# A change to a kernel

A Trainium2 kernel in raw Bass. Each change is traced through the code before it is run; then its result is given, and at the end why.

## The inputs

From the reference program:

~~~python
kernel_name = 'mk_macaron_d1_jaxref_r8_7b8864'
_drawn_inputs = setup_inputs
def setup_inputs(seed: int=0):
    np.random.seed(seed)
    _w = jnp.asarray
    def _L0_attn_setup():
        import jax, jax.numpy as jnp
        import numpy as np
        B, S, E, H, G = (2, 256, 256, 16, 4)
        D = E // H
        key = jax.random.key(seed)
        ks = jax.random.split(key, 7)
        scale = 1.0 / np.sqrt(E)
        x = jax.random.normal(ks[0], (B, S, E), dtype=jnp.float32)
        Wq = jax.random.normal(ks[1], (H, E, D), dtype=jnp.float32) * scale
        bq = jax.random.normal(ks[2], (H, D), dtype=jnp.float32) * 0.02
        Wk = jax.random.normal(ks[3], (G, E, D), dtype=jnp.float32) * scale
        bk = jax.random.normal(ks[4], (G, D), dtype=jnp.float32) * 0.02
        Wv = jax.random.normal(ks[5], (G, E, D), dtype=jnp.float32) * scale
        bv = jax.random.normal(ks[6], (G, D), dtype=jnp.float32) * 0.02
        return {'x': x, 'Wq': Wq, 'bq': bq, 'Wk': Wk, 'bk': bk, 'Wv': Wv, 'bv': bv}
    _L0_attn_in = _L0_attn_setup()
    def _L0_ffn_setup():
        import jax, jax.numpy as jnp
        import numpy as np
        H, I, E = (256, 512, 8)
        B, S = (2, 256)
        key = jax.random.key(seed)
        ks = jax.random.split(key, 5)
        scale = 0.02
        return {'hidden_states': jax.random.normal(ks[0], (B, S, H), dtype=jnp.float32), 'router_w': jax.random.normal(ks[1], (H, E), dtype=jnp.float32) * scale, 'gate_w': jax.random.normal(ks[2], (E, H, I), dtype=jnp.float32) * scale, 'up_w': jax.random.normal(ks[3], (E, H, I), dtype=jnp.float32) * scale, 'down_w': jax.random.normal(ks[4], (E, I, H), dtype=jnp.float32) * scale}
    _L0_ffn_in = _L0_ffn_setup()
    _d = {'L0_attn_x': _L0_attn_in['x'], 'L0_attn_Wq': _L0_attn_in['Wq'], 'L0_attn_bq': _L0_attn_in['bq'], 'L0_attn_Wk': _L0_attn_in['Wk'], 'L0_attn_bk': _L0_attn_in['bk'], 'L0_attn_Wv': _L0_attn_in['Wv'], 'L0_attn_bv': _L0_attn_in['bv'], 'L0_ffn_router_w': _L0_ffn_in['router_w'], 'L0_ffn_gate_w': _L0_ffn_in['gate_w'], 'L0_ffn_up_w': _L0_ffn_in['up_w'], 'L0_ffn_down_w': _L0_ffn_in['down_w']}
    _x0 = _d['L0_attn_x']
    _d['L0_attn_x'] = jax.random.normal(jax.random.fold_in(jax.random.key(seed), 1), (8, 256, 256), dtype=_x0.dtype)
    del _x0
    return _d
def setup_inputs(seed=0):
    import zlib
    import numpy as np
    out = dict(_drawn_inputs(seed))
    spreads = {}
    factors = {'L0_attn_bq': 8.0,
     'L0_attn_bk': 8.0,
     'L0_ffn_router_w': 4.376,
     'L0_ffn_gate_w': 4.08,
     'L0_ffn_up_w': 4.045,
     'L0_ffn_down_w': 4.043}
    for name, (base, spread) in spreads.items():
        noise = np.random.default_rng([zlib.crc32(name.encode()), seed]).standard_normal(out[name].shape)
        drawn = base * np.exp(spread * noise) if base else spread * noise
        out[name] = jnp.asarray(drawn.astype(out[name].dtype))
    for name, factor in factors.items():
        out[name] = (out[name] * factor).astype(out[name].dtype)
    return out
~~~

## The kernel

This version passes the check below. Parts that the changes do not touch are left out, as marked.

~~~python
from contextlib import ExitStack
import concourse.bass as bass
import numpy as np
from concourse import mybir
F32 = mybir.dt.float32
BF16 = mybir.dt.bfloat16
I32 = mybir.dt.int32
ALU = mybir.AluOpType
ACT = mybir.ActivationFunctionType
AX = mybir.AxisListType
P = 128
B, S, H = 8, 256, 256
T = B * S
NT = T // P
C = H // P
TB = S // P
NE, I = 8, 512
IC = I // P
BA = 5
TA = TB * BA
NO = 14
# ... lines 22 to 25 left out
NSB = NE + NO
NS = 2 * NE + NO
WE = 3 * C * I
NH, NG, D = 16, 4, 16
HG = NH // NG
PAD = 2 * T
EPS = 1e-5
RSQRT_MAGIC = float(0x5F3759DF)
NEG = -1e30
Q_PART = (0, 0, 0, 2, 1, 1)
K_PART = (2, 1, 0, 0, 0, 1)
KROWS = len(Q_PART) * D
# ... lines 38 to 48 stand in the diff
CONST_N = sum(CONST.values())
CONSTB = {"identb": P, "before": P, "ones": P, "iota": P, "toks": NT * 2, "mask": HG * P}
# ... lines 51 to 55 left out
def tile_of(p):
    return p if p < MIX or p >= NP else 2 * NE if p == MIX else p - 1
# ... lines 58 to 61 left out
def constants():
# ... lines 63 to 76 left out
    toks = np.zeros((P, NT, 2))
# ... lines 78 to 86 left out
def macaron(nc, x, wq, bq, wkv, bk, bv, router, wall, constf, constb, onerow,
            out):
    with ExitStack() as ctx:
        def sb(name, shape, dt=F32):
            return ctx.enter_context(nc.sbuf_tensor(name, shape, dt))
        def sem(name):
            return ctx.enter_context(nc.semaphore(name))
        def dram(name, shape, dt=F32):
# ... lines 95 to 100 stand in the diff
        wr = sb("wr", [P, C, NE])
        wrc = sb("wrc", [P, C, NE])
# ... lines 103 to 110 left out
        mv = sb("mv", [P, NT, 2])
        ve = sb("ve", [P, NT])
        hv = sb("hv", [P, NT], I32)
        rs = sb("rs", [P, NT], I32)
# ... lines 115 to 126 stand in the diff
        pos = sb("pos", [P, NT])
        gone = sb("gone", [P, TA])
# ... lines 129 to 142 left out
        rb = sb("rb", [P, NT], BF16)
        J = sb("J", [P, NT, NSB], BF16)
# ... lines 145 to 155 stand in the diff
                  ("xnT", (2, C, S)), ("PT", (2, 3 * 512)))
        area = sb("area", [P, full + sum(int(np.prod(d)) for _, d in shapes)])
# ... lines 158 to 179 left out
        xs, used = part(used, 2, H)
# ... lines 181 to 183 left out
        xg, used = part((QB - 1) * NH * S // 2, XG, H)
# ... lines 185 to 197 left out
        J1 = PTf[:, 0:NT * NV * NSB // 2].bitcast(BF16).rearrange("p (t k j) -> p t k j", t=NT, k=NV)
        OT = sb("OT", [P, 2, S])
        rc = sb("rc", [P, TB, HG])
        at = sb("at", [P, TB, HG * D])
        bank = [ctx.enter_context(nc.psum_tensor(f"bank{i}", [P, 512], F32)) for i in range(8)]
# ... lines 203 to 205 left out
        def cstb(name):
            return cb[:, CONSTB_AT[name]:CONSTB_AT[name] + CONSTB[name]]
        ident, identb = cst("ident"), cstb("identb")
        rsf = rs[:].bitcast(F32)
# ... lines 210 to 213 left out
        s_zero = sem("s_zero")
# ... lines 215 to 223 left out
        s_rs = [sem(f"s_rs{k}") for k in range(3)]
# ... lines 225 to 235 left out
        s_ex = [sem(f"s_ex{l}") for l in range(2)]
        s_oh = [sem(f"s_oh{l}") for l in range(2)]
        s_ra = [sem(f"s_ra{l}") for l in range(2)]
        s_ja = [sem(f"s_ja{l}") for l in range(2)]
# ... lines 240 to 243 left out
        s_jb = [sem(f"s_jb{l}") for l in range(2)]
# ... lines 245 to 247 left out
        f_g = [[sem(f"f_g{l}_{i}") for i in range(XG)] for l in range(2)]
# ... lines 249 to 281 left out
        a_o = sem("a_o")
        a_os = sem("a_os")
# ... lines 284 to 289 stand in the diff
        def tiles(k, i):
            b0, b1 = LN_GROUPS[k][i]
# ... lines 292 to 297 left out
        def ln_stats(k, i, seen):
            t0, t1 = tiles(k, i)
            nc.vector.wait_ge(dve, seen[0])
            for t in range(t0, t1):
                nc.vector.bn_aggr(mv[:, t, :], bn[:, t, :]).then_inc(dve, 1)
# ... lines 303 to 307 left out
            nc.vector.tensor_scalar(rs[:, t0:t1], hv[:, t0:t1], -1.0, RSQRT_MAGIC,
                                    ALU.mult, ALU.add).then_inc(s_st[k], 1)
        def link(ins, seen):
            seen[0] += 1
            ins.then_inc(dve, 1)
            nc.vector.wait_ge(dve, seen[0])
        def mark(ins, seen):
            seen[0] += 1
            ins.then_inc(dve, 1)
# ... lines 317 to 320 left out
        def newton(v, r, n, done, seen, steps=range(3)):
            for step in steps:
# ... lines 323 to 328 left out
                else:
                    last.then_inc(done, 1)
        def newton_dve(v, r, n, done, seen, beside=()):
# ... lines 332 to 348 left out
            last.then_inc(done, 1)
        def ln_newton(k, i, seen, eng=nc.gpsimd):
            t0, t1 = tiles(k, i)
            v, r, n = ve[:, t0:t1], rsf[:, t0:t1], nw[:, t0:t1]
            eng.wait_ge(s_st[k], i + 1)
            if eng is nc.gpsimd:
                newton(v, r, n, s_rs[k], seen)
                return
            beside = [lambda t=t: ln_sums(k, t, seen) for t in range(*tiles(k, i + 1))]
            newton_dve(v, r, n, s_rs[k], seen, beside)
# ... lines 359 to 368 stand in the diff
            nc.vector.wait_ge(s_x[b + 5], 32)
# ... lines 370 to 377 stand in the diff
            for t in round_tiles(b):
                mark(nc.vector.bn_aggr(mv[:, t, :], bn[:, t, :]), seen)
        def round_eps(b, seen):
            nc.vector.wait_ge(dve, seen[0])
            mark(nc.vector.tensor_scalar(of_round(ve[:], b), of_round(mv[:, :, 1], b), EPS, None, ALU.add), seen)
        def round_half(b, seen):
            nc.vector.wait_ge(dve, seen[0])
            mark(nc.vector.tensor_scalar(of_round(hv[:], b), of_round(ve[:].bitcast(I32), b), 1, None,
                                         ALU.arith_shift_right), seen)
        def round_guess(b, seen):
            nc.vector.wait_ge(dve, seen[0])
# ... lines 389 to 398 stand in the diff
            round_stats_done(b, seen)
            round_aggr(b, seen)
            round_eps(b, seen)
            round_half(b, seen)
            round_guess(b, seen)
        def ln_apply(b, eng=nc.vector, which=range(TB)):
            done, n = (s_rs[1], 1 + (b >= 1) + (b >= 4)) if b < 5 else (s_rs[2], b - 4)
            eng.wait_ge(done, n)
            if b >= 2:
                eng.wait_ge(s_xp[1], b - 1)
                eng.wait_ge(s_xn, TB * b)
            for i in which:
                t = TB * b + i
                eng.tensor_scalar(xn[:, b % 2, i, :], xt[:, t, :], mv[:, t, 0:1], rsf[:, t:t + 1],
                                  ALU.subtract, ALU.mult).then_inc(s_xn, 1)
        def ln_transpose(k, b, ps):
            if k == 0:
                nc.tensor.wait_ge(s_x[b], 16)
            elif k == 1:
                nc.tensor.wait_ge(s_xn, TB * (b + 1))
            else:
                nc.tensor.wait_ge(a_x3, NG * (b + 1))
            src = xn[:, b % 2] if k == 1 else xt[:, TB * b:TB * b + TB]
            o = ps[:].rearrange("p (c s) -> p c s", c=C)
            for i in range(TB):
                for c in range(C):
                    last = nc.tensor.transpose(o[:, c, i * P:(i + 1) * P],
                                               src[:, i, c * P:(c + 1) * P], ident)
            last.then_inc(s_xp[k], 1)
        def ln_evacuate(k, b, ps):
            nc.scalar.wait_ge(s_xp[k], b + 1)
            dst = xnT[:, b % 2] if k < 2 else xnrT[:]
            nc.scalar.copy(dst, ps[:].rearrange("p (c s) -> p c s", c=C)).then_inc(s_xs[k], 1)
# ... lines 432 to 438 left out
        def centre_dve():
            v = nc.vector
            v.wait_ge(s_wc, 1)
            v.tensor_tensor(wrc[:], wr[:], bank[5][:, 0:NE].unsqueeze(1).to_broadcast([P, C, NE]),
                            ALU.subtract).then_inc(s_wc, 1)
# ... lines 444 to 457 left out
        def logits_turn(phase):
            pe = nc.tensor
            t0, t1 = PHASE_TILES[phase]
            pe.wait_ge(s_lt, t1 // TB)
            for t in range(t0, t1):
                last = pe.transpose(bank[4][:, t * NE:(t + 1) * NE], lgT[:, t * P:(t + 1) * P], ident[0:NE, 0:NE])
            last.then_inc(s_lp[0], t1 // TB - t0 // TB)
# ... lines 465 to 472 left out
        def logits_copy(b, ps):
            a = nc.scalar
            a.wait_ge(s_lp[1], b + 1)
            a.copy(lg[:, TB * b:TB * b + TB], ps[:, 0:TB * NE].rearrange("p (t e) -> p t e", e=NE)).then_inc(s_ls, 1)
        def route_scale(l, phase):
            v = nc.vector
            t0, t1 = PHASE_TILES[phase]
            if l == 0:
                v.wait_ge(s_lp[0], t1 // TB)
                v.wait_ge(s_rs[0], phase + 1)
# ... lines 483 to 489 stand in the diff
        def route_exp(l, phase):
            a = nc.scalar
            t0, t1 = PHASE_TILES[phase]
            a.wait_ge(s_sg[l], phase + 1)
            a.activation(sg[:, t0:t1], sg[:, t0:t1], ACT.Exp, scale=-1.0).then_inc(s_ex[l], 1)
        def rows_written(eng, phase):
            if phase == 0:
                eng.wait_ge(s_rowa, 16 * BA)
            else:
                eng.wait_ge(s_rowb, 16 * (B - BA))
        def write_rows(eng, b):
# ... lines 501 to 538 stand in the diff
            link(v.tensor_tensor(rg[:, 0:TA], ranks[:, 0:TA * NE].rearrange("p (t e) -> p t e", e=NE),
                                 oh[:, 0:TA], ALU.mult), seen)
            link(v.tensor_reduce(pa[:], rg[:, 0:TA], AX.X, ALU.max), seen)
            mark(v.tensor_copy(rk[:, 0:TA], ranks[:, 0:TA * NE].rearrange("p (t e) -> p t e", e=NE)), seen)
            h = TA // 2
            for t in (0, h):
                v.tensor_tensor(R1[:, t:t + h, :], cstb("iota").unsqueeze(1).to_broadcast([P, h, P]),
                                pa[:, t:t + h].unsqueeze(2).to_broadcast([P, h, P]),
                                ALU.is_equal).then_inc(s_ja[l], 1)
        def slots(l, phase, seen, ps):
            v = nc.vector
# ... lines 550 to 567 stand in the diff
            v.wait_ge(dve, seen[0])
            mark(v.tensor_tensor(na[:, 1, :], ranks[:, P + NE:P + 2 * NE], na[:, 0, :], ALU.add), seen)
            mark(v.tensor_tensor(rk[:, TA:NT], ranks[:, TA * NE:P].rearrange("p (t e) -> p t e", e=NE),
                                 na[:, 0, :].unsqueeze(1).to_broadcast([P, NT - TA, NE]), ALU.add), seen)
            link(v.tensor_scalar(bt[:, 3, :], na[:, 0, :], float(P), None, ALU.min), seen)
            link(v.tensor_tensor(rem[:, 0, :], na[:, 1, :], bt[:, 3, :], ALU.subtract), seen)
            mark(v.tensor_tensor(bt[:, 2, :], cst("base"), bt[:, 3, :], ALU.subtract), seen)
            lower = cst("lower").rearrange("p (e f) -> p e f", e=NE)
            link(v.tensor_scalar(no[:], rem[:, 0, :], float(P), float(SUB - 1 - P), ALU.max, ALU.add), seen)
            link(v.tensor_scalar(no[:], no[:], SUB.bit_length() - 1, None, ALU.arith_shift_right), seen)
            link(v.tensor_tensor(lw[:], no[:].unsqueeze(1).to_broadcast([P, NE, NE]), lower, ALU.mult), seen)
# ... lines 579 to 585 left out
            link(v.scalar_tensor_tensor(out=rem[:, 1, :], in0=bt[:, 5, :], scalar=-float(SUB), in1=rem[:, 0, :],
                                        op0=ALU.mult, op1=ALU.add), seen)
            link(v.tensor_scalar(tl[:], rem[:, 1, :], float(P), -1.0, ALU.max, ALU.add), seen)
            link(v.tensor_scalar(tl[:], tl[:], P.bit_length() - 1, None, ALU.arith_shift_right), seen)
            mark(v.scalar_tensor_tensor(out=bt[:, 6, :], in0=bt[:, 5, :], scalar=float(SUB), in1=cst("end"),
                                        op0=ALU.mult, op1=ALU.add), seen)
            mark(v.tensor_tensor(bt[:, 7, :], bt[:, 5, :], bt[:, 0, :], ALU.add), seen)
            link(v.tensor_tensor(lw[:], tl[:].unsqueeze(1).to_broadcast([P, NE, NE]), lower, ALU.mult), seen)
            mark(v.tensor_scalar(bt[:, 7, :], bt[:, 7, :], -float(SUB), float(P), ALU.mult, ALU.add), seen)
            link(v.tensor_reduce(bt[:, 8, :], lw[:], AX.X, ALU.add), seen)
# ... lines 596 to 601 stand in the diff
            link(v.tensor_tensor(rg[:], rk[:], by_expert(cst("end")), ALU.is_ge), seen)
            mark(v.tensor_tensor(sg[:], rk[:], by_expert(bt[:, 6, :]), ALU.is_ge), seen)
            link(v.tensor_tensor(rg[:], rg[:], by_expert(bt[:, 3, :]), ALU.mult), seen)
            link(v.tensor_tensor(rg[:], rg[:], rk[:], ALU.add), seen)
            link(v.tensor_tensor(sg[:], sg[:], by_expert(bt[:, 7, :]), ALU.mult), seen)
            link(v.tensor_tensor(rg[:], rg[:], sg[:], ALU.add), seen)
            link(v.tensor_tensor(rg[:], rg[:], oh[:], ALU.mult), seen)
            mark(v.tensor_scalar(gone[:], pa[:], float(P), -float(P * NS), ALU.is_lt, ALU.mult), seen)
            link(v.tensor_reduce(pos[:], rg[:], AX.X, ALU.add), seen)
            link(v.tensor_tensor(pos[:, 0:TA], pos[:, 0:TA], gone[:], ALU.add), seen)
# ... lines 612 to 616 left out
        def rest_onehots(l):
            v = nc.vector
            v.tensor_tensor(J[:], jt[:].unsqueeze(2).to_broadcast([P, NT, NSB]),
                            cst("srow")[:, 0:NSB].unsqueeze(1).to_broadcast([P, NT, NSB]),
                            ALU.is_equal).then_inc(s_jj[l], 1)
            h = NT // 2
            for t in (0, h):
                v.tensor_tensor(R1[:, t:t + h, :], cstb("iota").unsqueeze(1).to_broadcast([P, h, P]),
                                rb[:, t:t + h].unsqueeze(2).to_broadcast([P, h, P]),
                                ALU.is_equal).then_inc(s_jb[l], 1)
# ... lines 627 to 637 stand in the diff
                                 cst("srow")[:, 0:NQ].unsqueeze(2).to_broadcast([P, NQ, NE]), ALU.is_le), seen)
            link(v.tensor_reduce(ef4[:, 0, :], eq4[:], AX.X, ALU.add), seen)
            link(v.tensor_scalar(ef4[:, 1, :], ef4[:, 0, :], float(NE - 1), float(P), ALU.min, ALU.mult), seen)
            v.tensor_scalar(widx[:], ef4[:, 1, :], cst("prow"), None, ALU.add).then_inc(s_us[l], 1)
            n = NO - 1
            link(v.tensor_tensor(eg[:], bt[0:1, 4, :].unsqueeze(1).to_broadcast([1, n, NE]),
                                 cst("srow")[0:1, 0:n].unsqueeze(2).to_broadcast([1, n, NE]), ALU.is_le), seen)
            link(v.tensor_reduce(ef[:, 0, :], eg[:], AX.X, ALU.add), seen)
            link(v.tensor_scalar(ef[:, 1, :], ef[:, 0, :], float(NE - 1), float(WE), ALU.min, ALU.mult), seen)
            v.tensor_copy(eoff[:, 0:n], ef[:, 1, :]).then_inc(s_us[l], 1)
            v.tensor_copy(eoff[:, n:n + 1], bt[0:1, 4, NE - 1:NE]).then_inc(s_us[l], 1)
        def warm(n=WARM, ps=bank[3]):
            for i in range(n):
                nc.tensor.matmul(ps[:], identb, cstb("mask"), start=True, stop=True)
        def first_ranks_pe(l, ranks, counts):
            pe = nc.tensor
            pe.wait_ge(s_oh[l], 1)
# ... lines 655 to 658 left out
            for s in range(1, TA):
                last = pe.matmul(ranks[:, s * NE:n], cstb("ones"), o2[:, 0:n - s * NE],
                                 start=False, stop=(s == TA - 1))
            last.then_inc(s_ra[l], 1)
        def first_counts_pe(ps):
            for t in range(TA):
                nc.tensor.matmul(ps[:, NV * NE:NV * NE + NE], cstb("ones"), oh[:, t, :],
                                 start=(t == 0), stop=(t == TA - 1))
        def first_slots_pe(l, ps):
            pe = nc.tensor
            for t in range(TA):
                if t == 0:
                    pe.wait_ge(s_ja[l], 2)
                if t == TA // 2:
                    pe.wait_ge(s_ja[l], 3)
                last = pe.matmul(ps[:, 0:NV * NE], R1[:, t, :], V1[:, t].rearrange("p k e -> p (k e)"),
                                 start=(t == 0), stop=(t == TA - 1))
            last.then_inc(s_sa[l], 1)
        def rest_ranks_pe(l, ranks):
            pe = nc.tensor
            pe.wait_ge(s_oh[l], 2)
            n = (NT - TA) * NE
            o2 = oh[:].rearrange("p t e -> p (t e)")[:, TA * NE:]
            pe.matmul(ranks[:, TA * NE:P], cstb("before"), o2, start=True, stop=False)
            for s in range(1, NT - TA):
                pe.matmul(ranks[:, TA * NE + s * NE:P], cstb("ones"), o2[:, 0:n - s * NE],
                          start=False, stop=(s == NT - TA - 1))
            for t in range(TA, NT):
                last = pe.matmul(ranks[:, P + NE:P + 2 * NE], cstb("ones"), oh[:, t, :],
                                 start=(t == TA), stop=(t == NT - 1))
# ... lines 689 to 697 stand in the diff
        def tiles_over(eng, l):
            eng.wait_ge(s_us[l], 3)
            return eng.value_load(eoff[0:1, NO - 1:NO], min_val=0, max_val=NO - 1)
        def gather_from(table, dst, j, done):
            nc.gpsimd.indirect_dma_start(
                dst, None, table, bass.IndirectOffsetOnAxis(ap=gidx[:, bass.ds(j, 1)], axis=0)).then_inc(done, 16)
        def gather(l, j):
# ... lines 705 to 711 stand in the diff
                ffn_out[l], bass.IndirectOffsetOnAxis(ap=sidx[:, bass.ds(t, 1)], axis=0),
                ob[:, j % OB, :], None, bounds_check=T - 1, oob_is_err=False).then_inc(f_s[l][j % OB], 16)
# ... lines 714 to 716 left out
        def scattered(l, n):
            p = nc.gpsimd
# ... lines 719 to 725 stand in the diff
            scatter(l, j - 1)
            if j == 2 * NE + NO:
# ... lines 728 to 735 left out
        def ffn_pool(l, seen):
            p = nc.gpsimd
# ... lines 738 to 748 stand in the diff
                if j == FIRST_B:
# ... lines 750 to 755 stand in the diff
                    gather(l, j + XG - 1)
                if STAGE <= j < STAGE + NQ:
# ... lines 758 to 783 left out
        def ffn_gate_up(l, j, off):
# ... lines 785 to 789 left out
            for m, done in ((0, f_gp), (1, f_up)):
                ps = bank[2 * m + j % 2]
# ... lines 792 to 807 left out
                last.then_inc(done[l], 1)
# ... lines 809 to 846 left out
        def ffn_pe(l):
            pe = nc.tensor
            offs = [(tile_of(j) % NE) * WE for j in range(NP)]
# ... lines 850 to 856 stand in the diff
                if j == MIX:
                    pe.wait_ge(s_sw, 16 * NQ * (l + 1))
                if j == MIX + 1:
                    ffn_transpose_hidden(l, MIX)
                ffn_gate_up(l, j, offs[j])
# ... lines 862 to 875 stand in the diff
            further_pe(l, NP, used, offs[NP - 1])
        def ffn_act(l):
# ... lines 878 to 904 left out
                        copy_hidden(n - 1)
# ... lines 906 to 930 stand in the diff
                if n >= OB:
# ... lines 932 to 938 stand in the diff
                v.wait_ge(f_up[l], n + 1)
                if not mixed(n):
                    if n >= 2:
                        v.wait_ge(f_y[l], n - 1)
                    out = hT[:, n % 2].rearrange("p i s -> p (i s)")
                else:
                    if mixed_before(n) >= 2:
                        v.wait_ge(f_hp[l], mixed_before(n) - 1)
                    out = hh[:, n % 2, :]
                v.tensor_tensor(out, sil[:, n % 2, :], bank[2 + n % 2][:], ALU.mult).then_inc(f_h[l], 1)
            def further(n, used):
# ... lines 950 to 952 left out
                with v.If(used > n - NP):
                    normalise(n)
                    hidden(n)
# ... lines 956 to 959 left out
            for j in range(NP):
                if j == 0:
# ... lines 962 to 986 stand in the diff
            if 0 in halves:
                pe.wait_ge(s_xs[1], b + 1)
            for m in halves:
                for c in range(C):
                    last = pe.matmul(ps[:, m * S:(m + 1) * S], wq_s[:, c, m * P:(m + 1) * P],
# ... lines 992 to 994 left out
        def a_proj_kv(b, ps=bank[6]):
# ... lines 996 to 999 left out
        def a_vt_act(b, ps=bank[6]):
# ... lines 1001 to 1004 left out
            a.copy(vT[NG * D:P], ps[NG * D:P, 0:S]).then_inc(a_vt, 1)
        def a_vt_pe(b, ps=bank[6]):
# ... lines 1007 to 1012 left out
        def a_split_act(b, ps=bank[7]):
# ... lines 1014 to 1035 left out
        def a_split_dve(b, ps=bank[6]):
            a_split_k(b, ps)
            a_split_v(b, ps)
        def a_split_k(b, ps=bank[6]):
# ... lines 1040 to 1043 left out
            v.tensor_scalar(k32[:], ps[0:NG * D, 0:S], bk_s[:], None, ALU.add).then_inc(a_k32, 1)
        def a_split_v(b, ps=bank[6]):
            v = nc.vector
            v.wait_ge(a_vp, b + 1)
            v.tensor_tensor(V[:, b % VB, :, :, 0:D],
                            ps[:, S:S + TB * NG * D].rearrange("p (t g d) -> p t g d", t=TB, g=NG),
                            bv_s[:].rearrange("p (g d) -> p g d", g=NG).unsqueeze(1).to_broadcast([P, TB, NG, D]),
                            ALU.add).then_inc(a_v, 1)
        def a_split_dve2(b, v=nc.vector):
# ... lines 1053 to 1055 left out
            v.tensor_tensor(qr[:], q32[:], qp[:, b % 2, 0], ALU.subtract).then_inc(a_qr, 1)
            v.wait_ge(a_qh, 2 * b + 2)
            v.tensor_tensor(kr[:], k32[:], kp[:, b % 2, 0], ALU.subtract).then_inc(a_qr, 1)
        def a_split_dve3(b, v=nc.vector):
            v.wait_ge(a_qm, 2 * b + 1)
            v.tensor_tensor(qp[:, b % 2, 2], qr[:], qp[:, b % 2, 1], ALU.subtract).then_inc(a_ql, 1)
            v.wait_ge(a_qm, 2 * b + 2)
            v.tensor_tensor(kp[:, b % 2, 2], kr[:], kp[:, b % 2, 1], ALU.subtract).then_inc(a_ql, 1)
        def a_stack(sp, b, parts=range(3)):
            r = b % QB
            if b >= QB and 0 in parts:
                sp.wait_ge(a_st, 3 * NG * (b - QB + 1))
            for part in parts:
                ready = (a_qh, a_qm, a_ql)[part]
                sp.wait_ge(ready, 2 * b + 1)
# ... lines 1071 to 1074 left out
                sp.wait_ge(ready, 2 * b + 2)
                third = kp[:, b % 2, part]
                for k in [k for k, q in enumerate(K_PART) if q == part]:
                    sp.dma_start(Ks[k * D:k * D + D, r].rearrange("d g s -> d (g s)"), third).then_inc(a_qs[r], 16)
        def stacks_written(b):
            return 16 * (len(Q_PART) + len(K_PART)) * (b // QB + 1)
        def a_max_row(sp, b):
            r = b % QB
            sp.wait_ge(a_ms, b + 1)
            sp.dma_start(Qs[KROWS:KROWS + 1, r].rearrange("o h s -> o (h s)"), mT[:]).then_inc(a_mq[r], 16)
# ... lines 1085 to 1107 left out
        def a_max_dve(m, u):
# ... lines 1109 to 1113 left out
            if u == 0:
                v.tensor_reduce(mxa[:, b % 2, 0, HG * g:HG * g + HG],
                                o[:].rearrange("p (h k) -> p h k", h=HG), AX.X, ALU.max).then_inc(a_am, 1)
            else:
                h0 = HG * g + 2 * (u - 1)
                v.tensor_reduce(mxa[:, b % 2, 1, h0:h0 + 2],
                                o[:].rearrange("p (h k) -> p h k", h=2), AX.X, ALU.max).then_inc(a_am, 1)
        def a_neg_dve(b):
# ... lines 1122 to 1125 left out
            v.tensor_scalar(nmx[:], mxa[:, b % 2], -1.0, None, ALU.mult).then_inc(a_nm, 1)
# ... lines 1127 to 1193 left out
        def a_heads_pe(n):
            pe = nc.tensor
            pe.wait_ge(a_os, n + 1)
            if n > LATE:
                pe.wait_ge(a_x3, n - 1)
            elif n == LATE:
                pe.wait_ge(a_am, 3 * NG * B)
            elif n >= 1:
                pe.wait_ge(a_x3, n)
# ... lines 1203 to 1214 left out
        def a_heads_add(n, seen):
            b, g = divmod(n, NG)
            nc.vector.wait_ge(dve, seen[0])
            xs = xt[:, TB * b:TB * b + TB, HG * D * g:HG * D * (g + 1)]
            nc.vector.tensor_tensor(xs, xs, at[:], ALU.add).then_inc(a_x3, 1)
# ... lines 1220 to 1223 left out
        def _(sp):
            for b in range(B):
                sp.dma_start(xt[:, TB * b:TB * b + TB, :],
                             x[S * b:S * b + S, :].rearrange("(t p) f -> p t f", p=P)).then_inc(s_x[b], 16)
            def load_expert(e):
                n = WE // 3
                for m in range(3):
                    sp.dma_start(W[:, e * WE + m * n:e * WE + (m + 1) * n],
# ... lines 1232 to 1237 stand in the diff
            for dst, src in ((wq_s[:], wq.rearrange("(c p) e -> p c e", p=P)),
                             (wkv_s[:], wkv.rearrange("(c p) e -> p c e", p=P)),
                             (bq_s[:], bq), (bk_s[:], bk), (bv_s[:], bv)):
                sp.dma_start(dst, src).then_inc(s_aw, 16)
            sp.wait_ge(s_fin[0], 1)
            for b in range(B):
                sp.dma_start(xt[:, TB * b:TB * b + TB, :],
                             x2d[S * b:S * b + S, :].rearrange("(t p) f -> p t f", p=P)).then_inc(s_x[b], 16)
            sp.dma_start(Ks[KROWS:KROWS + 1].rearrange("o r g s -> o (r g s)"), onerow).then_inc(s_one, 16)
            a_stack(sp, 0)
            a_stack(sp, 1)
            a_stack(sp, 2, (0, 1))
            a_max_row(sp, 0)
            a_stack(sp, 2, (2,))
            for b in range(B):
                if b + 1 < B:
# ... lines 1254 to 1259 stand in the diff
            nc.gpsimd.memset(V[:], 0.0).then_inc(s_const, 1)
            p.wait_ge(s_const, 1)
# ... lines 1262 to 1273 left out
            for n in range(NG * B):
# ... lines 1275 to 1281 left out
                if g == 3 and b < B - 3:
                    round_newton(b, seen)
                if n == LATE - 2:
# ... lines 1285 to 1290 stand in the diff
            a.dma_start(cf[:], constf).then_inc(s_cf, 16)
            a.dma_start(wr[:], router.rearrange("(c p) e -> p c e", p=P)).then_inc(s_wr, 16)
            a.dma_start(cb[:], constb).then_inc(s_cb, 16)
            for b in range(BA + 1):
                if b >= 2:
                    a.wait_ge(s_lr, b - 1)
                ln_evacuate(0, b, bank[6 + b % 2])
# ... lines 1298 to 1316 left out
            for n in range(NG * B):
# ... lines 1318 to 1336 left out
                if g == 3 and b >= 1:
                    logits_copy(b - 1, bank[6])
                if n == LATE:
                    route_exp(1, 0)
                if g == 3 and b + 4 < B:
                    ln_evacuate(1, b + 4, bank[6])
            write_rows(a, B - 1)
            ffn_act(1)
        @block.vector
# ... lines 1346 to 1351 stand in the diff
                if t == 1:
                    centre_dve()
# ... lines 1354 to 1358 left out
            route_choice(0, 0, seen)
# ... lines 1360 to 1391 left out
            for n in range(NG * B):
# ... lines 1393 to 1429 left out
                    round_guess(b, seen)
                if n == LATE:
# ... lines 1432 to 1447 stand in the diff
                a_heads_add(n, seen)
            ffn_dve(1, seen)
        @block.tensor
        def _(pe):
            pe.wait_ge(s_zero, 1)
            for i in range(WARM):
                pe.matmul(bank[3][:], R1[:, 0, :], R1[:, 0:4, :].rearrange("p t r -> p (t r)"), start=True, stop=True)
# ... lines 1455 to 1513 left out
            for n in range(NG * B):
# ... lines 1515 to 1544 left out
                if g == 0 and b + 3 < B:
                    if n >= 2:
                        pe.wait_ge(a_x3, n - 1)
# ... lines 1548 to 1596 left out
~~~

## The check

Each version is built for the chip and then run in the instruction-level simulator with its race detector on. The run must end, and the outputs must be finite and agree with the reference within bounds. A version can fail by a data race, a semaphore race, a deadlock, NaN or inf, wrong values, a read of memory that it has not written, or a refusal by the build. The simulator fills memory that was never written with NaN and refuses most reads of bytes that still belong to an earlier tile.

## Change 1, to the kernel above

~~~diff
--- before.py
+++ after.py
@@ -38,11 +38,12 @@
 EARLY = 3
 WARM = 10
 PHASE_TILES = ((0, TA), (TA, NT))
-NV = 11
+NV = 2
 XG, OB, QB, VB = NE, 4, 3, 4
 FIRST_B = 5
 STAGE = 8
-SIDE = (0, 3)
+SIDE = (0, 2)
+FINAL = B - 1
 LATE = NH // 4 * B - 7
 CONST = {"ident": P, "desc": NE, "lower": NE * NE, "srow": NSB, "base": NE, "end": NE, "over": NE, "prow": 1}
 CONST_AT = dict(zip(CONST, np.cumsum([0] + list(CONST.values())[:-1]).tolist()))
@@ -95,6 +96,7 @@
             return nc.dram_tensor(name, shape, dt).ap()
         rows = dram("rows", (T, H))
         x2d = dram("x2d", (T, H))
+        stats = [dram(f"stats{l}", (T, 4)) for l in range(2)]
         ffn_out = [x2d, out]
         W = sb("W", [P, NE * WE])
         xnrT = sb("xnrT", [P, C, S])
@@ -115,12 +117,11 @@
         nw = sb("nw", [P, NT])
         lg = sb("lg", [P, NT, NE])
         sg = sb("sg", [P, NT, NE])
-        pay = sb("pay", [P, NT, 3])
+        pay = sb("pay", [P, NT, 4])
+        mx = sb("mx", [P, NT])
         eq = sb("eq", [P, NT, NE])
         pm = sb("pm", [P, NT])
         oh = sb("oh", [P, NT, NE], BF16)
-        pr = sb("pr", [P, NT, 3])
-        vals = sb("vals", [P, NT, NV], BF16)
         rk = sb("rk", [P, NT, NE])
         rg = sb("rg", [P, NT, NE])
         pa = sb("pa", [P, TA], BF16)
@@ -145,11 +146,10 @@
         R1 = sb("R1", [P, NT, P], BF16)
         JV = sb("JV", [P, 2 * 3 * S], BF16)
         V1 = JV[:, 0:TA * NV * NE].rearrange("p (t k e) -> p t k e", t=TA, k=NV)
-        sl = sb("sl", [P, NV, NSB])
         tf = sb("tf", [P, NSB])
         sidx = sb("sidx", [P, NS], I32)
         gidx = sb("gidx", [P, NS], I32)
-        ms = sb("ms", [P, 3, NS])
+        ms = sb("ms", [P, NS, 4])
         half = QB * NH * S // 2
         full = QB * (NH + NG) * S // 2
         shapes = (("xt", (NT, H)), ("q32", (2, S)), ("qr", (2, S)), ("qp", (2, 3, S)), ("xn", (2, TB, H)),
@@ -284,6 +284,8 @@
         a_ot = sem("a_ot")
         a_x3 = sem("a_x3")
         s_sw = sem("s_sw")
+        s_py = sem("s_py")
+        s_pt = sem("s_pt")
         s_fin = [sem(f"s_fin{l}") for l in range(2)]
         block = ctx.enter_context(nc.Block())
         LN_GROUPS = (((0, BA), (BA, B)), ((0, 1), (1, 4), (4, 5)))
@@ -359,10 +361,14 @@
         def of_round(a, b):
             a = a.rearrange("p (b t) -> p b t", t=TB)
             lo, hi = max(b - 1, 0), b + 5
+            if b == FINAL:
+                return a[:, B - 2:B]
             if b == 0:
                 return a[:, hi:hi + 1]
             return a[:, lo:hi + 1:hi - lo] if hi < B else a[:, lo:lo + 1]
         def round_tiles(b):
+            if b == FINAL:
+                return range(TB * (B - 2), NT)
             return ([TB * (b - 1) + i for i in range(TB)] if b >= 1 else []) + \
                    ([TB * (b + 5) + i for i in range(TB)] if b + 5 < B else [])
         def round_stats_next(b, seen):
@@ -370,8 +376,8 @@
             for t in range(TB * (b + 5), TB * (b + 6)):
                 mark(nc.vector.bn_stats(bn[:, t, :], xt[:, t, :]), seen)
         def round_stats_done(b, seen):
-            nc.vector.wait_ge(a_x3, NG * b)
-            for t in range(TB * (b - 1), TB * b):
+            nc.vector.wait_ge(a_x3, NG * B if b == FINAL else NG * b)
+            for t in range(TB * (b - 1), NT if b == FINAL else TB * b):
                 mark(nc.vector.bn_stats(bn[:, t, :], xt[:, t, :]), seen)
         def round_aggr(b, seen):
             nc.vector.wait_ge(dve, seen[0])
@@ -389,10 +395,10 @@
             nc.vector.tensor_scalar(of_round(rs[:], b), of_round(hv[:], b), -1.0, RSQRT_MAGIC,
                                     ALU.mult, ALU.add).then_inc(s_st[2], 1)
         def round_last(seen):
-            round_stats(B, seen)
-            round_newton(B, seen)
+            round_stats(FINAL, seen)
+            round_newton(FINAL, seen)
         def round_newton(b, seen, *part):
-            eng, steps = (nc.vector, newton_dve) if b == B else (nc.gpsimd, newton)
+            eng, steps = (nc.vector, newton_dve) if b == FINAL else (nc.gpsimd, newton)
             eng.wait_ge(s_st[2], b + 1)
             steps(of_round(ve[:], b), of_round(rsf, b), of_round(nw[:], b), s_rs[2], seen, *part)
         def round_stats(b, seen):
@@ -483,7 +489,7 @@
                 raw = bank[4][:, t0 * NE:t1 * NE].rearrange("p (t e) -> p t e", e=NE)
             else:
                 v.wait_ge(s_ls, t1 // TB)
-                v.wait_ge(s_rs[2], t1 // TB + 1)
+                v.wait_ge(s_rs[2], (t1 // TB + 1, FINAL + 1)[phase])
                 raw = lg[:, t0:t1]
             v.tensor_tensor(sg[:, t0:t1], raw, rsf[:, t0:t1].unsqueeze(2).to_broadcast([P, t1 - t0, NE]),
                             ALU.mult).then_inc(s_sg[l], 1)
@@ -501,38 +507,35 @@
             eng.wait_ge(a_x3, NG * (b + 1))
             eng.dma_start(rows[S * b:S * b + S, :].rearrange("(t p) f -> p t f", p=P),
                           xt[:, TB * b:TB * b + TB, :]).then_inc(s_rowa if b < BA else s_rowb, 16)
-        def route_choice(l, phase, seen, parts=(0, 1, 2)):
+        def route_choice(l, phase, seen):
             v = nc.vector
             t0, t1 = PHASE_TILES[phase]
             n = t1 - t0
-            sgt, eqt, pmt, payt, prt, valst = (a[:, t0:t1] for a in (sg, eq, pm, pay, pr, vals))
-            mxt = payt[:, :, 0]
+            sgt, eqt, pmt, payt, mxt = (a[:, t0:t1] for a in (sg, eq, pm, pay, mx))
             desc = cst("desc").unsqueeze(1).to_broadcast([P, n, NE])
-            if 0 in parts:
-                mark(v.tensor_copy(payt[:, :, 1], mv[:, t0:t1, 0]), seen)
-                mark(v.tensor_copy(payt[:, :, 2], rsf[:, t0:t1]), seen)
-                v.wait_ge(s_ex[l], phase + 1)
-                link(v.tensor_scalar(sgt, sgt, 1.0, None, ALU.add), seen)
-                link(v.reciprocal(sgt, sgt), seen)
-                link(v.tensor_reduce(mxt, sgt, AX.X, ALU.max), seen)
-            if 1 in parts:
-                link(v.tensor_tensor(eqt, sgt, mxt.unsqueeze(2).to_broadcast([P, n, NE]), ALU.is_equal), seen)
-                link(v.tensor_tensor(eqt, eqt, desc, ALU.mult), seen)
-                link(v.tensor_reduce(pmt, eqt, AX.X, ALU.max), seen)
-                v.tensor_tensor(oh[:, t0:t1], desc, pmt.unsqueeze(2).to_broadcast([P, n, NE]),
-                                ALU.is_equal).then_inc(s_oh[l], 1)
-            if 2 in parts:
-                mark(v.tensor_copy(valst[:, :, 0:2], cstb("toks").rearrange("p (t k) -> p t k", k=2)[:, t0:t1]), seen)
-                link(v.tensor_copy(valst[:, :, 2:5], payt), seen)
-                link(v.tensor_tensor(prt, payt, valst[:, :, 2:5], ALU.subtract), seen)
-                link(v.tensor_copy(valst[:, :, 5:8], prt), seen)
-                mark(v.tensor_tensor(valst[:, :, 8:11], prt, valst[:, :, 5:8], ALU.subtract), seen)
+            mark(v.tensor_copy(payt[:, :, 1], mv[:, t0:t1, 0]), seen)
+            mark(v.tensor_copy(payt[:, :, 2], rsf[:, t0:t1]), seen)
+            v.wait_ge(s_ex[l], phase + 1)
+            link(v.tensor_scalar(sgt, sgt, 1.0, None, ALU.add), seen)
+            link(v.reciprocal(sgt, sgt), seen)
+            link(v.tensor_reduce(mxt, sgt, AX.X, ALU.max), seen)
+            v.tensor_scalar(payt[:, :, 0], mxt, 0.5, None, ALU.mult).then_inc(s_py, 1)
+            link(v.tensor_tensor(eqt, sgt, mxt.unsqueeze(2).to_broadcast([P, n, NE]), ALU.is_equal), seen)
+            link(v.tensor_tensor(eqt, eqt, desc, ALU.mult), seen)
+            link(v.tensor_reduce(pmt, eqt, AX.X, ALU.max), seen)
+            v.tensor_tensor(oh[:, t0:t1], desc, pmt.unsqueeze(2).to_broadcast([P, n, NE]),
+                            ALU.is_equal).then_inc(s_oh[l], 1)
+        def write_stats(eng, l, phase):
+            t0, t1 = PHASE_TILES[phase]
+            eng.wait_ge(s_py, 2 * l + phase + 1)
+            eng.dma_start(stats[l][P * t0:P * t1, :].rearrange("(t p) k -> p t k", p=P),
+                          pay[:, t0:t1, :]).then_inc(s_pt, 16)
+        toks = cstb("toks").rearrange("p (t k) -> p t k", k=NV)
         def first_values(l, seen):
             v = nc.vector
-            v.wait_ge(dve, seen[0])
             v.wait_ge(s_oh[l], 1)
             v.tensor_tensor(V1, oh[:, 0:TA].unsqueeze(2).to_broadcast([P, TA, NV, NE]),
-                            vals[:, 0:TA].unsqueeze(3).to_broadcast([P, TA, NV, NE]), ALU.mult).then_inc(s_ja[l], 1)
+                            toks[:, 0:TA].unsqueeze(3).to_broadcast([P, TA, NV, NE]), ALU.mult).then_inc(s_ja[l], 1)
         def first_ranks(l, seen, ranks):
             v = nc.vector
             v.wait_ge(s_ra[l], 1)
@@ -550,18 +553,13 @@
             j0, n = ((0, NE), (NE, NSB))[phase]
             done = (s_ia, s_ib)[phase][l]
             v.wait_ge((s_sa, s_sb)[phase][l], 1)
-            link(v.tensor_copy(sl[:, :, 0:n], ps[:, 0:NV * n].rearrange("p (k j) -> p k j", k=NV)), seen)
-            link(v.scalar_tensor_tensor(out=tf[:, 0:n], in0=sl[:, 0, 0:n], scalar=float(PAD), in1=sl[:, 1, 0:n],
+            link(v.scalar_tensor_tensor(out=tf[:, 0:n], in0=ps[:, 0:n], scalar=float(PAD), in1=ps[:, n:2 * n],
                                         op0=ALU.add, op1=ALU.add), seen)
             v.tensor_scalar(gidx[:, j0:j0 + n], tf[:, 0:n], float((TA * P, T)[phase] - 1), None,
                             ALU.min).then_inc(done, 1)
             v.tensor_copy(sidx[:, j0:j0 + n], tf[:, 0:n]).then_inc(done, 1)
-            msj = ms[:, :, j0:j0 + n]
-            link(v.tensor_tensor(msj, sl[:, 2:5, 0:n], sl[:, 5:8, 0:n], ALU.add), seen)
-            link(v.tensor_tensor(msj, msj, sl[:, 8:11, 0:n], ALU.add), seen)
             if phase == 0:
                 mark(v.tensor_copy(na[:, 0, :], ps[:, NV * NE:NV * NE + NE]), seen)
-            link(v.tensor_scalar(msj[:, 0], msj[:, 0], 0.5, None, ALU.mult), seen)
         def rest_places(l, seen, ranks):
             v = nc.vector
             v.wait_ge(s_nb[l], 1)
@@ -596,6 +594,8 @@
             mark(v.tensor_tensor(bt[:, 4, :], bt[:, 8, :], tl[:], ALU.add), seen)
             link(v.scalar_tensor_tensor(out=bt[:, 7, :], in0=bt[:, 8, :], scalar=float(P), in1=bt[:, 7, :],
                                         op0=ALU.mult, op1=ALU.add), seen)
+        def rest_positions(l, seen):
+            v = nc.vector
             def by_expert(a):
                 return a.unsqueeze(1).to_broadcast([P, NT, NE])
             link(v.tensor_tensor(rk[:], rk[:], by_expert(bt[:, 2, :]), ALU.add), seen)
@@ -627,11 +627,8 @@
         def rest_values(l):
             v = nc.vector
             v.wait_ge(s_jj[l], 1)
-            h = NT // 2
-            for t in (0, h):
-                v.tensor_tensor(J1[:, t:t + h], J[:, t:t + h].unsqueeze(2).to_broadcast([P, h, NV, NSB]),
-                                vals[:, t:t + h].unsqueeze(3).to_broadcast([P, h, NV, NSB]),
-                                ALU.mult).then_inc(s_jb[l], 1)
+            v.tensor_tensor(J1, J[:].unsqueeze(2).to_broadcast([P, NT, NV, NSB]),
+                            toks.unsqueeze(3).to_broadcast([P, NT, NV, NSB]), ALU.mult).then_inc(s_jb[l], 1)
         def rest_experts(l, seen):
             v = nc.vector
             link(v.tensor_tensor(eq4[:], bt[:, 1, :].unsqueeze(1).to_broadcast([P, NQ, NE]),
@@ -689,9 +686,8 @@
             last.then_inc(s_nb[l], 1)
         def rest_slots_pe(l, ps):
             pe = nc.tensor
+            pe.wait_ge(s_jb[l], 3)
             for t in range(NT):
-                if t % (NT // 2) == 0:
-                    pe.wait_ge(s_jb[l], 3 + t // (NT // 2))
                 last = pe.matmul(ps[:, 0:NV * NSB], R1[:, t, :], J1[:, t].rearrange("p k j -> p (k j)"),
                                  start=(t == 0), stop=(t == NT - 1))
             last.then_inc(s_sb[l], 1)
@@ -705,7 +701,9 @@
             table = (x, rows)[l]
             if l == 1 and j < NE:
                 table = rows[0:TA * P]
-            gather_from(table, xg[:, j % XG, :], tile_of(j), f_g[l][j % XG])
+            t = tile_of(j)
+            gather_from(table, xg[:, j % XG, :], t, f_g[l][j % XG])
+            gather_from(stats[l][0:TA * P] if j < NE else stats[l], ms[:, t, :], t, f_g[l][j % XG])
         def scatter(l, j):
             t = tile_of(j)
             nc.gpsimd.indirect_dma_start(
@@ -719,7 +717,7 @@
             for j in range(n - OB, n):
                 p.wait_ge(f_s[l][j % OB], 16 * (j // OB + 1))
             if n < 2 * NE + NO:
-                p.wait_ge(f_g[l][n % XG], 16 * (n // XG + 1))
+                p.wait_ge(f_g[l][n % XG], 32 * (n // XG + 1))
         def further_pool(l, j, used):
             p = nc.gpsimd
             p.wait_ge(f_o[l], j)
@@ -738,11 +736,9 @@
             p.wait_ge(s_ia[l], 2)
             if l == 1:
                 rows_written(p, 0)
+            p.wait_ge(s_pt, 32 * l + 16)
             for j in range(XG):
                 gather(l, j)
-            if l == 1:
-                round_newton(B - 2, seen)
-                round_newton(B - 1, seen)
             for j in range(1, NP):
                 p.wait_ge(f_o[l], j)
                 scatter(l, j - 1)
@@ -750,6 +746,7 @@
                     p.wait_ge(s_ib[l], 2)
                     if l == 1:
                         rows_written(p, 1)
+                    p.wait_ge(s_pt, 32 * l + 32)
                     for n in range(NE, FIRST_B + XG - 1):
                         gather(l, n)
                 if FIRST_B <= j and j + XG - 1 <= NP:
@@ -850,7 +847,10 @@
             for j in range(NP):
                 if j == 0:
                     ffn_transpose(l, 0)
-                    warm(3)
+                    if l == 0:
+                        warm(3)
+                    else:
+                        ln_transpose(2, B - 1, bank[4])
                 if l == 0 and j < NE:
                     pe.wait_ge(s_w[j], 48)
                     pe.nop().then_inc(s_pace, 1)
@@ -862,14 +862,12 @@
                 if j + 1 < NP:
                     ffn_transpose(l, j + 1)
                 if l == 1 and j == 0:
-                    ln_transpose(2, B - 1, bank[4])
-                if l == 1 and j == 1:
                     logits(B - 1, bank[7])
                 if j == SIDE[l]:
                     rest_ranks_pe(l, bank[7])
                 if j >= 1:
                     ffn_down(l, j - 1, offs[j - 1])
-                if j == SIDE[l] + 2:
+                if j == SIDE[l] + 3:
                     rest_slots_pe(l, bank[4])
                 if j == MIX - 2:
                     used = tiles_over(pe, l)
@@ -906,25 +904,26 @@
             for j in range(NP):
                 if j == 0:
                     copy_tile(0)
+                    if l == 1:
+                        ln_evacuate(2, B - 1, bank[4])
                 if j == MIX + 1:
                     copy_hidden(MIX)
                 gate(j)
                 if j + 1 < NP:
                     copy_tile(j + 1)
                 if l == 1 and j == 0:
-                    ln_evacuate(2, B - 1, bank[4])
+                    logits_copy(B - 1, bank[7])
                 if l == 1 and j == 1:
-                    logits_copy(B - 1, bank[7])
                     route_exp(1, 1)
             further(NP, tiles_over(a, l))
         def ffn_dve(l, seen):
             v = nc.vector
             def normalise(n):
-                v.wait_ge(f_g[l][n % XG], 16 * (n // XG + 1))
+                v.wait_ge(f_g[l][n % XG], 32 * (n // XG + 1))
                 if n >= 2:
                     v.wait_ge(f_xp[l], n - 1)
                 t = tile_of(n)
-                v.tensor_scalar(xs[:, n % 2, :], xg[:, n % XG, :], ms[:, 1, t:t + 1], ms[:, 2, t:t + 1],
+                v.tensor_scalar(xs[:, n % 2, :], xg[:, n % XG, :], ms[:, t, 1:2], ms[:, t, 2:3],
                                 ALU.subtract, ALU.mult).then_inc(f_xl[l], 1)
             def finish(n):
                 v.wait_ge(f_y[l], n + 1)
@@ -932,7 +931,7 @@
                     v.wait_ge(f_s[l][n % OB], 16 * (n // OB))
                 t = tile_of(n)
                 v.scalar_tensor_tensor(out=ob[:, n % OB, :], in0=bank[6][:, 0:H],
-                                       scalar=ms[:, 0, t:t + 1], in1=xg[:, n % XG, :],
+                                       scalar=ms[:, t, 0:1], in1=xg[:, n % XG, :],
                                        op0=ALU.mult, op1=ALU.add).then_inc(f_o[l], 1)
             def hidden(n):
                 v.wait_ge(f_si[l], n + 1)
@@ -962,25 +961,26 @@
                     normalise(0)
                 if j + 1 < NP:
                     normalise(j + 1)
-                hidden(j)
                 if l == 1 and j == 0:
                     round_last(seen)
                 if l == 1 and j == 1:
                     route_scale(1, 1)
-                if l == 1 and j == 2:
+                hidden(j)
+                if l == 1 and j == 1:
                     route_choice(1, 1, seen)
                 if j == SIDE[l]:
                     rest_places(l, seen, bank[7])
                 if j == SIDE[l] + 1:
+                    rest_positions(l, seen)
+                if j == SIDE[l] + 2:
                     rest_onehots(l)
-                if j == SIDE[l] + 2:
                     rest_values(l)
-                if j == SIDE[l] + 3:
-                    rest_experts(l, seen)
                 if j >= 1:
                     finish(j - 1)
-                if j == SIDE[l] + 2:
+                if j == SIDE[l] + 3:
                     slots(l, 1, seen, bank[4])
+                if j == SIDE[l] + 4:
+                    rest_experts(l, seen)
             further(NP, tiles_over(v, l))
         def a_proj_q(b, ps=bank[7], halves=(0, 1)):
             pe = nc.tensor
@@ -1232,6 +1232,8 @@
                                  wall[e * P:(e + 1) * P, m * n:(m + 1) * n]).then_inc(s_w[e], 16)
             for e in range(EARLY):
                 load_expert(e)
+            write_stats(sp, 0, 0)
+            write_stats(sp, 0, 1)
             for e in range(EARLY, NE):
                 sp.wait_ge(s_pace, e - EARLY + 1)
                 load_expert(e)
@@ -1254,6 +1256,8 @@
                     a_max_row(sp, b + 1)
                 if b + 3 < B:
                     a_stack(sp, b + 3)
+            write_stats(sp, 1, 0)
+            write_stats(sp, 1, 1)
         @block.gpsimd
         def _(p):
             seen = [0]
@@ -1285,6 +1289,8 @@
                     round_newton(B - 3, seen, (0, 1))
                 if n == LATE - 1:
                     round_newton(B - 3, seen, (2,))
+                if LATE + 2 <= n < LATE + 5:
+                    round_newton(B - 2, seen, (n - LATE - 2,))
             ffn_pool(1, seen)
         @block.scalar
         def _(a):
@@ -1346,6 +1352,7 @@
         def _(v):
             seen = [0]
             v.memset(R1[:, 0:4, :], 0.0).then_inc(s_zero, 1)
+            v.memset(pay[:], 0.0).then_inc(s_zero, 1)
             v.memset(avg, 1.0 / H).then_inc(s_avg, 1)
             for t in range(*tiles(0, 0)):
                 ln_sums(0, t, seen)
@@ -1432,16 +1439,13 @@
                     route_scale(1, 0)
                     round_stats(B - 2, seen)
                 if n == LATE + 1:
-                    route_choice(1, 0, seen, (0, 1))
+                    route_choice(1, 0, seen)
                 if n == LATE + 2:
-                    route_choice(1, 0, seen, (2,))
                     first_values(1, seen)
                 if n == LATE + 3:
                     first_ranks(1, seen, bank[4])
                 if n == LATE + 5:
                     slots(1, 0, seen, bank[4][:, P:])
-                if n == LATE + 6:
-                    round_stats(B - 1, seen)
             for n in (NG * B - 2, NG * B - 1):
                 a_heads_sum(n, seen)
                 a_heads_div(n, seen)
~~~

### Trace

1. Hunks in order.
- Constants: `NV` 11→2, `SIDE` (0,3)→(0,2), `FINAL = B - 1` = 7.
- New DRAM `stats[l]` (T,4). `pay` widens to 4, `mx` is new, `pr`, `vals` and `sl` go, and `ms` becomes [P, NS, 4].
- New semaphores `s_py`, `s_pt`.
- Last norm round: `FINAL` covers batches 6 and 7 in one round; `route_scale` waits for 8.
- `route_choice` loses its parts; new `write_stats`; `first_values` multiplies by `toks`.
- `slots` reads `ps` directly for both operands.
- `rest_positions` is split off; `rest_values` becomes one instruction.
- `gather` issues two indirect DMAs, so `f_g` waits become 32 per use.
- `ffn_pool` waits on `s_pt`; PE, ACT and DVE turns move within `ffn_*`.
- SP issues `write_stats` (0,0), (0,1) after three experts, and (1,0), (1,1) at its end. Pool runs round 6 at n = 27..29. DVE zeroes `pay`.

2. Constants and views. `V1` takes TA*NV*NE = 10*2*8 = 160 elements, far below JV's 1536. `J1` takes 16*2*22/2 = 352 words of `PTf`. PSUM use falls to 44 columns in phase 1, and to 16 plus 8 in phase 0. All shrink; `stats` is DRAM. Shapes agree: `toks` has k = 2 = NV.

3. Does the norm round merge lose a count? `s_st[2]` gets one increment per round 0..7, and the `FINAL` newton waits 8. `s_rs[2]` gets seven increments from Pool (rounds 0..6) and one from DVE, and `route_scale(1, 1)` waits `FINAL + 1` = 8, the whole sum. Phase 0 waits 5+1 = 6, rounds 0..5, when DVE has not yet issued its own. Round 6 covers batch 5 (`lo` = 5, `hi` = 11); round 7 covers `a[:, 6:8]` and tiles 12..15 after `a_x3` ≥ 32. Batches 5, 6, 7 are all covered.

4. Does the moved work hang layer 1? PE at j=0: transpose(0), `ln_transpose(2, 7, bank[4])`, gate/up(0), transpose(1), `logits(7)`. ACT: copy(0), evacuate, gate(0), copy(1), `logits_copy`. DVE: normalise(0), (1), `round_last`, hidden(0). At j=1 DVE normalises 2, then `route_scale` waits `s_ls` 8, which ACT reaches at its j=0. DVE's `route_choice` waits `s_ex[1]` 2; ACT issues `route_exp` after copy(2), whose input normalise(2) precedes. At j=2 `rest_ranks_pe` needs `s_oh` 2, already issued at j=1. At j=4 `rest_values` gives `s_jb` 3; PE uses it at j=5 after `ffn_down(4)`, and DVE's `slots` follows `finish(4)`, so Pool's j=5 turn gets both `f_o` ≥ 5 and `s_ib`. `normalise(8)` at j=7 is served by that turn. No cycle in the printed lines.

5. Is `bank[4]` free at the earlier `ln_transpose`? It waits `a_x3` ≥ 32; DVE's phase 0 `slots` at n = 30 precedes the last `a_heads_add` on the same queue. The order holds.

6. `pay` contents. Columns 1, 2 are copied under `mark`, then `link` waits for the count that includes them, then the 0.5 multiply into column 0 increments `s_py`. Column 3 comes from the memset. A DMA after `s_py` therefore sees all four. Rewriting `pay` in layer 1 against layer 0's DMA read: DVE waited on `f_g[0]` for gathers that Pool issued after `s_pt` ≥ 32, so the reads are over. The extra `s_zero` increment comes second on DVE, after the R1 memset that PE's `s_zero` ≥ 1 wants.

7. `gather` counts. Both DMAs of one tile increment the same `f_g[l][j % XG]`, and every printed waiter asks for 32*(n//XG+1), the full total; a slot's next gather comes after `f_o`. No partial threshold exists there. `gidx` is clamped to TA*P - 1 in phase 0, so `stats[l][0:TA * P]` is never left.

8. New operands in `slots`: `in0=ps[:, 0:n]`, `in1=ps[:, n:2 * n]`. Before, `sl` was copied to SBUF first. Is that legal? The Trainium skill's page "PSUM — Partial Sum Buffer" states that a VectorE instruction may take at most one tensor input from PSUM, and that with two, the second reads as zeros without an error. So `tf` loses the k = 1 part of the token number. This is a real fault: wrong token indices where that behaviour is followed, or a refusal where a builder enforces it. The skill names no build error for it, so a refusal is possible but not shown.

9. `s_pt` in layer 0. Writers on SP: `write_stats(sp, 0, 0)` waits `s_py` ≥ 1 and issues a DMA with +16; `write_stats(sp, 0, 1)` waits `s_py` ≥ 2 and issues another +16 on the same semaphore, with no wait for the first to finish. Reader on Pool: `p.wait_ge(s_pt, 32 * l + 16)` = 16, then eight gathers from `stats[0][0:TA * P]`. Can the second DMA be in flight before Pool passes 16? It needs only `s_py` = 2, from DVE's `route_choice(0, 1)`. The call itself is in lines left out, but inside `ffn_dve` only `l == 1` calls it, and at j = SIDE[0] = 0 `rest_places(0)` already needs the ranks of phase 1, which need `s_oh[0]` ≥ 2. So DVE issues it before that point. The first printed DVE wait that depends on Pool's stats gathers is `normalise(0)`'s `f_g`; no printed line makes `route_choice(0, 1)` wait for Pool to pass 16.

10. Does DMA order rescue it? The skill's page "DMA: Bandwidth & Descriptors" says a DMA's increments come per engine, that completion is not FIFO per issuing engine, and that two DMAs in flight on one semaphore can fill an intermediate threshold before the first has landed. With, say, 10 increments from the first and 6 from the second, `s_pt` = 16 while tiles 0..9 of `stats[0]` are not all written. So the wait can be met by different increments, and the gather may read unwritten DRAM. The passing code keeps separate semaphores for such partial waits: `s_rowa` and `s_rowb`, each awaited in full.

11. The same question in layer 1. The third DMA starts at `s_py` 3; the wait is 48. `route_choice(1, 1)` comes at DVE j=1, after `normalise(0)` waited for a gather that follows the 48 wait. So the fourth DMA cannot start before Pool has passed 48. Threshold 32 and threshold 64 are full sums. Only layer 0's 16 is exposed.

12. SP's position: `write_stats(sp, 0, 1)` stands before `load_expert(3)`. It needs phase 1 routing, which does not use expert weights in the printed lines, so expert loading is not blocked.

13. Weighing. Two faults stand: the shared `s_pt` at threshold 16, visible to an ordering check whatever the timing, and two PSUM inputs in `slots`. The second would come first only if the build refuses it. The semaphore fault arises at Pool's first `s_pt` wait of layer 0. The forecast is a semaphore race on `s_pt`, with a build refusal over the PSUM operands as the next candidate.

Verdict before the run: it fails with a semaphore race (chance of passing: 7 in 100).

### Result

The version was refused by the build.

~~~text
AssertionError: scalar_tensor_tensor: in0 and in1 cannot both be in PSUM; an instruction reads at most one non-scalar input from PSUM (copy one to SBUF first)
  line 1598, in kernel: macaron(nc, *args, out)
  line 1351, in macaron: @block.vector
  line 1369, in _: slots(0, 0, seen, bank[1])
  line 556, in slots: link(v.scalar_tensor_tensor(out=tf[:, 0:n], in0=ps[:, 0:n], scalar=float(PAD), in1=ps[:, n:2 * n],
~~~

## Trying a fix

Step 8 names it: `slots(0, 0, seen, bank[1])` hands one `scalar_tensor_tensor` both `ps[:, 0:n]` and `ps[:, n:2 * n]`; one needs an SBUF copy, and `tf` is free. No other printed instruction repeats it. Step 9's `s_pt` fault, hidden behind the refusal, is mended too: each stats DMA follows the previous one's completion.

~~~diff
--- before.py
+++ after.py
@@ -529,4 +529,5 @@
             t0, t1 = PHASE_TILES[phase]
             eng.wait_ge(s_py, 2 * l + phase + 1)
+            eng.wait_ge(s_pt, 16 * (2 * l + phase))
             eng.dma_start(stats[l][P * t0:P * t1, :].rearrange("(t p) k -> p t k", p=P),
                           pay[:, t0:t1, :]).then_inc(s_pt, 16)
@@ -554,5 +555,6 @@
             done = (s_ia, s_ib)[phase][l]
             v.wait_ge((s_sa, s_sb)[phase][l], 1)
-            link(v.scalar_tensor_tensor(out=tf[:, 0:n], in0=ps[:, 0:n], scalar=float(PAD), in1=ps[:, n:2 * n],
+            link(v.tensor_copy(tf[:, 0:n], ps[:, n:2 * n]), seen)
+            link(v.scalar_tensor_tensor(out=tf[:, 0:n], in0=ps[:, 0:n], scalar=float(PAD), in1=tf[:, 0:n],
                                         op0=ALU.add, op1=ALU.add), seen)
             v.tensor_scalar(gidx[:, j0:j0 + n], tf[:, 0:n], float((TA * P, T)[phase] - 1), None,
~~~

The copy moves the second operand to SBUF, and `link` completes it before the in-place add, so one PSUM input remains. The new waits ask for 0, 16, 32 and 48, each the full total of the earlier stats DMAs, so a later increment is ordered after those that Pool's wait counts. SP waits only for its own DMAs, and neither a semaphore nor space is added. The chief risk is a left-out line that no longer fits the moved turns or the 32-count gathers. Chance of passing: 72 in 100.

The patched version passed the check.

The run confirms that the patched version builds and passes the check; it was not run on a chip. The copy into `tf` cures the operand fault. The wait in `write_stats` was not tested alone, so the need for it is not proven. It gives up the overlap of layer 0's two stats DMAs; in layer 1 it adds nothing that steps 6 and 11 had not found ordered. One semaphore per phase, as with `s_rowa` and `s_rowb`, would keep the overlap.

## Why change 1 failed

The operand rule decides the case. This builder enforces it, and the skill page on PSUM states the same limit for VectorE on the chip. Before the change, `link(v.tensor_copy(sl[:, :, 0:n], ps[:, 0:NV * n]...` moved the sums to SBUF, so the add took both inputs, `sl[:, 0, 0:n]` and `sl[:, 1, 0:n]`, from there. The change removed that copy.

On a chip. The build refuses this version, so no program exists and nothing reaches a chip.

The trace in hindsight. Step 8 found the line and the rule, but left a refusal as "possible but not shown", and step 13 ranked the semaphore first. A build check on operands acts before any instruction runs, so a broken operand rule that the build enforces had to rank above every runtime fault. The operands were enough to show the broken rule; that this builder enforces it is shown by the message, not by the skill page.

Steps 9 and 10 name a second fault, on `s_pt` at threshold 16. No run met it: the refusal came first, and the patched version already held the wait against it. The argument rests on the code alone, and layer 0's phase 1 call of `route_choice` stands in lines left out. By it, the second increment was ordered neither after Pool's wait nor after the first DMA's increments; the patched version supplies the second of these orders.

Step 5 holds for the reader that it names, layer 1's phase 0 `slots` on `bank[4][:, P:]`; it argues no other use of `bank[4]`. The refused version never ran, so it tested none of step 4's ordering; the patched version keeps those turns, and its run ended.

To carry over. When a change drops a PSUM to SBUF copy and feeds the bank straight into a two-input Vector instruction, count the PSUM tensor inputs: with two, this builder refuses the kernel. Rank such an operand fault ahead of any race that only a run could show.
